# A change to a kernel

A Trainium2 kernel in raw Bass. Each change is traced through the code before it is run; then its result is given, and at the end why.

## The inputs

From the reference program:

~~~python
kernel_name = 'mk_metaformer_d4_conv_nchw384_r4_38385e'
~~~

The reference program's inputs, by name, type and shape:

~~~text
x: float32 [16, 96, 16, 16]
L0_conv_w_large: float32 [96, 1, 13, 13]
L0_conv_w_small: float32 [96, 1, 3, 3]
L0_conv_g_l: float32 [96]
L0_conv_b_l: float32 [96]
L0_conv_m_l: float32 [96]
L0_conv_v_l: float32 [96]
L0_conv_g_s: float32 [96]
L0_conv_b_s: float32 [96]
L0_conv_m_s: float32 [96]
L0_conv_v_s: float32 [96]
L0_conv_g_i: float32 [96]
L0_conv_b_i: float32 [96]
L0_conv_m_i: float32 [96]
L0_conv_v_i: float32 [96]
L0_ffn_gate_w: float32 [96, 4]
L0_ffn_gate_b: float32 [4]
L0_ffn_w1: float32 [4, 96, 384]
L0_ffn_b1: float32 [4, 384]
L0_ffn_w2: float32 [4, 384, 96]
L0_ffn_b2: float32 [4, 96]
L1_conv_Wq: float32 [96, 24]
L1_conv_q_scale: float32 [96]
L1_conv_q_bias: float32 [96]
L1_conv_Wk: float32 [96, 96]
L1_conv_k_scale: float32 [96]
L1_conv_k_bias: float32 [96]
L1_conv_Wv: float32 [192, 96]
L1_conv_v_scale: float32 [192]
L1_conv_v_bias: float32 [192]
L1_conv_Wp: float32 [24, 192]
L1_conv_p_scale: float32 [24]
L1_conv_p_bias: float32 [24]
L1_conv_Wo: float32 [96, 24]
L1_conv_o_scale: float32 [96]
L1_conv_o_bias: float32 [96]
L1_ffn_gate_w: float32 [96, 4]
L1_ffn_gate_b: float32 [4]
L1_ffn_w1: float32 [4, 96, 384]
L1_ffn_b1: float32 [4, 384]
L1_ffn_w2: float32 [4, 384, 96]
L1_ffn_b2: float32 [4, 96]
L2_conv_w_v: float32 [96, 1, 3, 3]
L2_conv_b_v: float32 [96]
L2_conv_w_q: float32 [96, 1, 3, 3]
L2_conv_b_q: float32 [96]
L2_conv_w_k: float32 [96, 1, 3, 3]
L2_conv_b_k: float32 [96]
L2_conv_w_off1: float32 [96, 1, 3, 3]
L2_conv_b_off1: float32 [96]
L2_conv_ln_g: float32 [96]
L2_conv_ln_b: float32 [96]
L2_conv_w_off2: float32 [2, 96]
L2_conv_w_out: float32 [96, 96]
L2_ffn_gate_w: float32 [96, 4]
L2_ffn_gate_b: float32 [4]
L2_ffn_w1: float32 [4, 96, 384]
L2_ffn_b1: float32 [4, 384]
L2_ffn_w2: float32 [4, 384, 96]
L2_ffn_b2: float32 [4, 96]
L3_conv_wq_dw: float32 [96, 1, 3, 3]
L3_conv_wq_bn_g: float32 [96]
L3_conv_wq_bn_b: float32 [96]
L3_conv_wq_bn_m: float32 [96]
L3_conv_wq_bn_v: float32 [96]
L3_conv_wq_pw: float32 [128, 96]
L3_conv_wkv_dw: float32 [96, 1, 3, 3]
L3_conv_wkv_bn_g: float32 [96]
L3_conv_wkv_bn_b: float32 [96]
L3_conv_wkv_bn_m: float32 [96]
L3_conv_wkv_bn_v: float32 [96]
L3_conv_wkv_pw: float32 [256, 96]
L3_conv_wo: float32 [96, 128]
L3_conv_bo: float32 [96]
L3_ffn_W1: float32 [384, 96]
L3_ffn_b1: float32 [384]
L3_ffn_W2: float32 [96, 384]
L3_ffn_b2: float32 [96]
~~~

## The kernel

This version passes the check below. Parts that the changes do not touch are left out, as marked.

~~~python
from contextlib import ExitStack
import numpy as np
import concourse.bass as bass
from concourse import mybir
F32 = mybir.dt.float32
F32R = mybir.dt.float32r
ALU = mybir.AluOpType
ACT = mybir.ActivationFunctionType
AX = mybir.AxisListType
P = 128
C = 96
CB = C + 1
NI = 16
SIDE = 16
PIX = SIDE * SIDE
NT = NI * PIX // P
# ... lines 17 to 19 left out
NG = C // GC
NE, HID = 4, 4 * C
KC = HID // P
# ... lines 23 to 41 left out
def stay_awake(pe, bank, ident, count):
    for _ in range(count):
        pe.matmul(bank[:, 0:P], ident[:, :], ident[:, :], start=True, stop=True)
# ... lines 45 to 68 left out
    def sb(self, name, shape, dtype=F32):
        return self.ctx.enter_context(self.nc.sbuf_tensor(f"{self.tag}_{name}", shape, dtype))
# ... lines 71 to 91 left out
        self.T, self.bank = T, bank
# ... lines 93 to 103 left out
        T, rs, mu = self.T, self.rs, self.mu
# ... lines 105 to 148 left out
def l0_conv(nc, T, A):
    with ExitStack() as ctx:
# ... lines 151 to 153 left out
        xt = s.sb("xt", [P, NG, NI, SIDE])
# ... lines 155 to 163 left out
        mhalf = s.sb("mhalf", [P, 3 * NG])
# ... lines 165 to 170 left out
        tp = [s.psum(f"tp{i}", [P, 512]) for i in range(2)]
# ... lines 172 to 182 left out
        work = WeightWork(s, T, tp[0])
        block = ctx.enter_context(nc.Block())
        @block.sync
        def _(sp):
# ... lines 187 to 189 left out
            sp.dma_start(T["ident"][:, :], A["ident"]).then_inc(ident_in, 16)
# ... lines 191 to 193 left out
        def _(pool):
            pool.memset(mhalf[:, :], -0.5).then_inc(mhalf_set, 1)
            pool.wait_ge(mhalf_set, 1)
            pool.wait_ge(v_eps, 1)
            pool.tensor_tensor(inv[:, :, :], shift[:, :, :], mhalf[:, :].rearrange("p (k g) -> p k g", k=3),
                               ALU.pow).then_inc(bn_pow, 1)
            for h in range(2):
                half = slice(h * SIDE, (h + 1) * SIDE)
                pool.wait_ge(ln_var, h + 1)
                pool.tensor_tensor(rstd[:, half], var[:, half], mhalf[:, 0:SIDE], ALU.pow).then_inc(ln_rstd, 1)
        @block.scalar
        def _(act):
# ... lines 206 to 219 left out
            for g2 in range(NG // 2):
                act.wait_ge(turned, g2 + 1)
                act.activation(xt[:, 2 * g2:2 * g2 + 2, :, :].rearrange("p g i r -> p (g i r)"), tp[g2 % 2][:, :],
# ... lines 223 to 284 left out
        def _(pe):
            ident = T["ident"]
            pe.wait_ge(ident_in, 16)
            pe.wait_ge(xn_done, 2)
            for g2 in range(NG // 2):
                if g2 >= 2:
                    pe.wait_ge(xt_done, g2 - 1)
                for k in range(4):
                    g, h = 2 * g2 + k // 2, k % 2
                    last = pe.transpose(tp[g2 % 2][:, k * P:(k + 1) * P], xn[:, h, GC * g:GC * (g + 1), :]
                                        .rearrange("p c x -> p (c x)"), ident[:, :])
                last.then_inc(turned, 1)
            def conv_group(g):
# ... lines 298 to 303 left out
                for n, r in enumerate(order):
                    d = r - KL // 2
                    lo, hi = max(0, -d), min(SIDE, SIDE - d)
                    last = pe.matmul(out[:, :, lo:hi], full[:, g * KL + r, :, :].rearrange("p c x -> p (c x)"),
                                     xt[:, g, :, lo + d:hi + d], start=(n == 0), stop=(n == KL - 1))
                last.then_inc(conv_done, 1)
            def turn_back(g):
# ... lines 311 to 313 left out
                for h in range(2):
                    last = pe.transpose(bp[g % 2][:, h * P:(h + 1) * P], conv[:, g % 2, h * P:(h + 1) * P],
                                        ident[:, :])
# ... lines 317 to 356 left out
class ExpertFront:
    def __init__(self, nc, ctx):
        s = Scope(nc, ctx, "front")
        self.w1h = s.sb("w1h", [CB, NE * KC, P], F32R)
        self.w1l = s.sb("w1l", [CB, NE * KC, P], F32R)
        self.xn = s.sb("xn", [P, GT, C])
        self.xt = s.sb("xt", [CB, 2, GW])
        self.xh = s.sb("xh", [CB, 2, GW], F32R)
        self.xl = s.sb("xl", [CB, 2, GW], F32R)
        self.stats = s.sb("stats", [P, GT, 6])
        self.mean, self.var, self.rstd, self.mhalf, self.smax = (s.sb(n, [P, GT]) for n in
                                                                 ("mean", "var", "rstd", "mhalf", "smax"))
# ... lines 369 to 372 left out
    def begin(self, s, T, layer, tp, gp):
        self.T, self.tp, self.gp = T, tp, gp
# ... lines 375 to 383 left out
    def pool_rstd(self, pool):
        pool.wait_ge(self.var_done, 1)
        pool.tensor_tensor(self.rstd[:, :], self.var[:, :], self.mhalf[:, :], ALU.pow).then_inc(self.rstd_done, 1)
# ... lines 387 to 401 left out
    def dve_low(self, dve):
        dve.wait_ge(self.xt_done, 1)
        dve.tensor_tensor(self.xl[0:C, 0, :], self.xt[0:C, 0, :], self.xh[0:C, 0, :].bitcast(F32), ALU.subtract
                          ).then_inc(self.xl_done, 1)
    def dve_logits(self, dve, chain):
        dve.wait_ge(self.gates_in, 1)
        gate_logits(dve, chain, self, self.gp.rearrange("p (t e) -> p t e", e=NE), self.logit_done, self.gates_read)
# ... lines 409 to 414 left out
    def act_tokens(self, act):
        act.wait_ge(self.turned, 1)
        act.activation(self.xh[0:C, 0, :], self.tp[0:C, :], ACT.Copy)
        act.activation(self.xt[0:C, 0, :], self.tp[0:C, :], ACT.Copy).then_inc(self.xt_done, 1)
    def pe_turn(self, pe):
        pe.wait_ge(self.xn_done, 1)
        for j in range(GT):
            last = pe.transpose(self.tp[0:C, j * P:(j + 1) * P], self.xn[:, j, :], self.T["ident"][:, :])
        last.then_inc(self.turned, 1)
    def pe_gates(self, pe):
        pe.wait_ge(self.loaded, 64)
        pe.wait_ge(self.xt_done, 1)
        for j in range(GT):
            last = pe.matmul(self.gp[:, j * NE:(j + 1) * NE], self.xt[:, 0, j * P:(j + 1) * P], self.gw[:, :],
                             start=True, stop=True)
        last.then_inc(self.gates_in, 1)
def token_moments(dve, chain, N, lo, hi, eps):
    part = slice(lo, hi)
    d, m, v, st = N.diff[:, part], N.mean[:, part], N.var[:, part], N.stats[:, part, :]
# ... lines 434 to 440 left out
class ThirdFront:
    def __init__(self, nc, ctx):
# ... lines 443 to 447 left out
        self.diff, self.mean, self.var, self.rstd, self.mhalf = (s.sb(n, [P, NT]) for n in
                                                                 ("diff", "mean", "var", "rstd", "mhalf"))
    def begin(self, s, T, tp, bank):
        self.T, self.tp = T, tp
        self.consts, self.var_done, self.rstd_done, self.xn_done, self.turned, self.step = (
            s.sem(f"next_{n}") for n in ("consts", "var_done", "rstd_done", "xn_done", "turned", "step"))
        return self
    def make_diag(self, eng, w):
        shape = [C, KS * KS, C]
        return eng.tensor_tensor(self.diag[:, w, :, :], self.T["ident"][0:C, 0:C].unsqueeze(1).broadcast_to(shape),
                                 self.T["l2_taps"][:, w, :].unsqueeze(2).broadcast_to(shape), ALU.mult)
    def pool_weights(self, pool):
        pool.memset(self.mhalf[:, :], -0.5).then_inc(self.consts, 1)
        pool.memset(self.xp[:, :, :, :], 0.0).then_inc(self.consts, 1)
        pool.wait_ge(self.consts, 2)
        for w in (2, 1, 0):
            ins = self.make_diag(pool, w)
        ins.then_inc(self.consts, 1)
        pool.wait_ge(self.consts, 3)
    def pool_rstd(self, pool):
        pool.wait_ge(self.var_done, 1)
        pool.tensor_tensor(self.rstd[:, 0:8], self.var[:, 0:8], self.mhalf[:, 0:8], ALU.pow
# ... lines 470 to 483 left out
    def pe_turn(self, pe):
        pe.wait_ge(self.xn_done, 1)
        for t in range(4):
            ins = pe.transpose(self.tp[0:C, t * P:(t + 1) * P], self.xn[:, 0, t, :], self.T["ident"][:, :])
# ... lines 488 to 490 left out
    def act_tokens(self, act):
        act.wait_ge(self.consts, 2)
        act.wait_ge(self.turned, 1)
        act.activation(self.xp[:, 0, :, :].rearrange("c (i y) x -> c i y x", i=2)[:, :, 1:SIDE + 1, 1:SIDE + 1],
                       self.tp[0:C, :].rearrange("c (i y x) -> c i y x", i=2, x=SIDE), ACT.Copy)
class FourthFront:
    def __init__(self, nc, ctx):
# ... lines 498 to 505 left out
        self.diff, self.mean, self.var, self.rstd, self.mhalf = (s.sb(n, [P, NT]) for n in
                                                                 ("diff", "mean", "var", "rstd", "mhalf"))
    def begin(self, s, T, tp, bank):
        self.T, self.tp, self.bank = T, tp, bank
        (self.consts, self.var_done, self.rstd_done, self.xn_done, self.turned, self.folded, self.vw_in, self.step) = (
            s.sem(f"next_{n}") for n in ("consts", "var_done", "rstd_done", "xn_done", "turned", "folded", "vw_in",
                                         "step"))
        return self
    def pool_weights(self, pool):
# ... lines 515 to 517 left out
        chain = Chain(pool, self.consts)
        pool.memset(self.mhalf[:, :], -0.5)
        chain.sync(pool.memset(self.xp[:, :, :, :], 0.0))
        chain.sync(pool.tensor_scalar(shift[:, :], bn[:, 3, :], BN_EPS, None, ALU.add))
        chain.sync(pool.tensor_tensor(inv[:, :], shift[:, :], self.mhalf[0:C, 0:2], ALU.pow))
# ... lines 523 to 530 left out
    def pool_rstd(self, pool):
        pool.wait_ge(self.var_done, 1)
        pool.tensor_tensor(self.rstd[:, 0:8], self.var[:, 0:8], self.mhalf[:, 0:8], ALU.pow
# ... lines 534 to 549 left out
    def pe_turn(self, pe):
        pe.wait_ge(self.xn_done, 1)
        for t in range(2):
            ins = pe.transpose(self.tp[0:C, t * P:(t + 1) * P], self.xn[:, 0, t, :], self.T["ident"][:, :])
# ... lines 554 to 559 left out
    def act_tokens(self, act):
        act.wait_ge(self.folded, 1)
        act.wait_ge(self.turned, 1)
        act.activation(self.xp[:, 0, 1:SIDE + 1, 1:SIDE + 1],
                       self.tp[0:C, 0:PIX].rearrange("c (y x) -> c y x", x=SIDE), ACT.Copy)
def moe(nc, T, A, layer, follow=None):
    w1, w2, gw, b2 = T["moe"][layer]
    X, ident, F = T["X"], T["ident"], T["front"]
    w1h, w1l, xn, xt, xh, xl, gate = F.w1h, F.w1l, F.xn, F.xt, F.xh, F.xl, F.gate
    STEPS = NT // GT
    UPS = 4
    with ExitStack() as ctx:
        s = Scope(nc, ctx, f"moe{layer}")
        hid = s.sb("hid", [P, NE * KC, GW])
        up = [s.psum(f"up{i}", [P, 512]) for i in range(UPS)]
        tp = s.psum("tp", [P, 512])
        gp = s.psum("gp", [P, 512])
        dn = [s.psum(f"dn{i}", [P, 512]) for i in range(2)]
        scores = gp[:, 0:GT * NE]
        names = ("consts", "var_done", "rstd_done", "logit_done", "exp_done", "dve_step", "xn_done", "turned",
                 "xt_done", "xl_done", "gates_in", "gates_read", "up_done", "hid_done", "down_done", "added")
        (consts, var_done, rstd_done, logit_done, exp_done, dve_step, xn_done, turned, xt_done, xl_done, gates_in,
         gates_read, up_done, hid_done, down_done, added) = (s.sem(n) for n in names)
        if layer == 0:
            F.begin(s, T, 0, tp, scores)
        if follow:
            follow.begin(s, T, tp, gp)
# ... lines 587 to 606 left out
        def _(pool):
            if layer == 0:
                pool.memset(F.mhalf[:, :], -0.5)
                pool.memset(F.euler[:, :], float(np.e)).then_inc(consts, 1)
                pool.wait_ge(consts, 1)
                pool.memset(xt[C:CB, :, :], 1.0).then_inc(consts, 1)
                pool.wait_ge(consts, 2)
# ... lines 614 to 617 left out
            def rstd_of(g):
                pool.wait_ge(var_done, g)
                pool.tensor_tensor(F.rstd[:, :], F.var[:, :], F.mhalf[:, :], ALU.pow).then_inc(rstd_done, 1)
# ... lines 621 to 631 left out
        def _(dve):
# ... lines 633 to 642 left out
            def low_of(g, p):
                wait(dve, xt_done, g)
                dve.tensor_tensor(xl[0:C, p, :], xt[0:C, p, :], xh[0:C, p, :].bitcast(F32), ALU.subtract
# ... lines 646 to 702 left out
        def _(act):
            def gelus(g, e):
                for k in range(KC):
                    n = e * KC + k
                    if k == 0:
                        wait(act, down_done, NE * (g - 1) + e + 1)
                    wait(act, up_done, NE * KC * g + n + 1)
                    act.activation(hid[:, n, :], up[n % UPS][:, :], ACT.Gelu).then_inc(hid_done, 1)
            def turned_out(g, p):
                wait(act, turned, g)
                act.activation(xh[0:C, p, :], tp[0:C, :], ACT.Copy)
                act.activation(xt[0:C, p, :], tp[0:C, :], ACT.Copy).then_inc(xt_done, 1)
            if layer == 0:
                act.wait_ge(consts, 2)
                act.activation(xh[C:CB, :, :], xt[C:CB, :, :], ACT.Copy)
                act.activation(xl[C:CB, :, :], xt[C:CB, :, :], ACT.Copy, scale=0.0)
# ... lines 719 to 722 left out
            gelus(0, 0)
            def step(g, p, last):
                gelus(g, 1)
                gelus(g, 2)
                if not last:
                    turned_out(g + 1, 1 - p)
                gelus(g, 3)
                if not last:
                    gelus(g + 1, 0)
# ... lines 732 to 735 left out
        def _(pe):
            def turn(g):
                wait(pe, xn_done, g)
                wait(pe, xt_done, g - 1)
                for j in range(GT):
                    last = pe.transpose(tp[0:C, j * P:(j + 1) * P], xn[:, j, :], ident[:, :])
                last.then_inc(turned, 1)
            def gates(g, p):
                wait(pe, xt_done, g)
                wait(pe, gates_read, g - 1)
                for j in range(GT):
                    last = pe.matmul(scores[:, j * NE:(j + 1) * NE], xt[:, p, j * P:(j + 1) * P], gw[:, :],
                                     start=True, stop=True)
                last.then_inc(gates_in, 1)
            def ups(g, p, e):
                if e == 0:
                    wait(pe, xl_done, g)
                for k in range(KC):
                    n = e * KC + k
                    wait(pe, hid_done, NE * KC * g + n - UPS + 1)
                    bank = up[n % UPS][:, :]
# ... lines 757 to 768 left out
            def step(g, p, last):
                for e in range(1, NE):
# ... lines 771 to 782 left out
                    if e == NE - 2 and not last:
                        turn(g + 1)
# ... lines 785 to 795 left out
            if follow:
                stay_awake(pe, up[0], ident, 11)
def l1_attention(nc, T, A):
    X, ident = T["X"], T["ident"]
# ... lines 800 to 804 left out
    with ExitStack() as ctx:
# ... lines 806 to 831 left out
        mhalf = s.sb("mhalf", [P, NT])
# ... lines 833 to 837 left out
        names = ("consts", "vs_ones", "w_scaled", "w2_in", "w2_done", "sel_done", "w_high", "w_low", "var_done",
# ... lines 839 to 841 left out
        S = {n: s.sem(n) for n in names}
        F = T["front"].begin(s, T, 1, m1, m1[:, 0:GT * NE])
# ... lines 844 to 852 left out
        def _(pool):
            pool.memset(mhalf[:, :], -0.5).then_inc(S["consts"], 1)
            pool.memset(vs[:, :, :, :], 1.0).then_inc(S["vs_ones"], 1)
            pool.wait_ge(S["consts"], 1)
            def rstd_of(n, part):
                pool.wait_ge(S["var_done"], n + 1)
                pool.tensor_tensor(rstd[:, part], var[:, part], mhalf[:, part], ALU.pow).then_inc(S["rstd_done"], 1)
# ... lines 860 to 1078 left out
        def _(pe):
# ... lines 1080 to 1085 left out
            def turn_tokens(b):
# ... lines 1087 to 1089 left out
                for t in range(2):
                    last = pe.transpose(m3[:, t * P:(t + 1) * P], xn[:, b % 2, t, :], ident[:, :])
# ... lines 1092 to 1157 left out
            def turn_heads(b):
                wait(pe, S["ro_done"], b + 1)
                wait(pe, S["unit_done"], min(3 * (b + 3) + 2, 3 * NB))
                for a in range(2):
                    for t in range(2):
                        last = pe.transpose(m2[0:C, a * PIX + t * P:a * PIX + (t + 1) * P],
                                            ro[:, t, a * C:(a + 1) * C], ident[:, :])
                last.then_inc(S["ht_in"], 1)
            def turn_maxima(b):
# ... lines 1167 to 1169 left out
                for t in range(2):
                    last = pe.transpose(m3[:, t * P:(t + 1) * P], nmax[:, t, :, :].rearrange("p r n -> p (r n)"),
                                        ident[:, :])
# ... lines 1173 to 1223 left out
            stay_awake(pe, sc_ps[0], ident, 6)
# ... lines 1225 to 1234 left out
def l2_conv(nc, T, A):
    X, ident = T["X"], T["ident"]
# ... lines 1237 to 1242 left out
    B = T["third"]
    diag, xn, xp, stats, diff, mean, var, rstd, mhalf = (B.diag, B.xn, B.xp, B.stats, B.diff, B.mean, B.var, B.rstd,
                                                         B.mhalf)
    with ExitStack() as ctx:
# ... lines 1247 to 1251 left out
        on = s.sb("on", [P, C])
# ... lines 1253 to 1261 left out
        at = s.sb("at", [BLK, 2, N3, KPIX])
# ... lines 1263 to 1268 left out
        tp, qp, ky, fp, vp, vb, mix0, mix1 = (s.psum(n, [P, 512]) for n in
                                              ("tp", "qp", "ky", "fp", "vp", "vb", "mix0", "mix1"))
# ... lines 1271 to 1278 left out
        S = {n: s.sem(n) for n in names}
        F = T["front"].begin(s, T, 2, tp, tp[:, 0:GT * NE])
# ... lines 1281 to 1286 left out
        def _(pool):
            def rstd_of(n):
                part = slice(*BATCHES[n])
                pool.wait_ge(S["var_done"], n)
                pool.tensor_tensor(rstd[:, part], var[:, part], mhalf[:, part], ALU.pow).then_inc(S["rstd_done"], 1)
            def offsets_rstd(p):
                pool.wait_ge(S["ovar_done"], p + 1)
                pool.tensor_tensor(orstd[:, :], ovar[:, :], mhalf[:, 0:1], ALU.pow).then_inc(S["orstd_done"], 1)
# ... lines 1295 to 1325 left out
        def _(dve):
            chain = Chain(dve, S["dve_step"])
            def sums(lo, hi):
                for t in range(lo, hi):
                    last = dve.bn_stats(stats[:, t, :], X[:, t, :])
                return last
            def moments(st, d, m, v, eps):
                dve.tensor_tensor(d, st[:, :, 1], st[:, :, 4], ALU.subtract)
                dve.tensor_tensor(m, st[:, :, 1], st[:, :, 4], ALU.add)
                chain.sync(dve.tensor_tensor(v, st[:, :, 2], st[:, :, 5], ALU.add))
                dve.scalar_tensor_tensor(out=d, in0=d, scalar=0.25, in1=d, op0=ALU.mult, op1=ALU.mult)
                dve.tensor_scalar(m, m, 0.5, None, ALU.mult)
                chain.sync(dve.tensor_scalar(v, v, 1.0 / C, eps, ALU.mult, ALU.add))
                chain.sync(dve.tensor_tensor(v, v, d, ALU.add))
            def token_moments(n):
                part = slice(*BATCHES[n])
                moments(stats[:, part, :], diff[:, part], mean[:, part], var[:, part], 1e-6)
# ... lines 1343 to 1351 left out
            def offset_moments(p):
                wait(dve, S["on_in"], p + 1)
                chain.sync(dve.bn_stats(ostats[:, 0, :], on_ps))
                moments(ostats[:, :, :], odiff[:, :], omean[:, :], ovar[:, :], L2_LN_EPS)
# ... lines 1356 to 1390 left out
            for p in range(NP + 2):
# ... lines 1392 to 1414 left out
                if p in (0, 2):
                    chain.sync(sums(*BATCHES[1 + p // 2]))
# ... lines 1417 to 1426 left out
        def _(act):
            def tokens_out(p):
# ... lines 1429 to 1431 left out
                act.activation(images(p)[:, :, 1:SIDE + 1, 1:SIDE + 1],
                               tp[0:C, :].rearrange("c (i y x) -> c i y x", i=2, x=SIDE), ACT.Copy
# ... lines 1434 to 1448 left out
            def queries_out(p):
                wait(act, S["q_in"], p + 1)
                wait(act, S["at_in"], 2 * (p - 1))
                act.activation(q[:, p % 2, :, :].rearrange("c i n -> c (i n)"), qp[0:C, :], ACT.Identity,
# ... lines 1453 to 1507 left out
        def _(pe):
            def turn(p):
                wait(pe, S["xn_done"], p + 1)
                wait(pe, S["xp_done"], p)
                for t in range(4):
                    ins = pe.transpose(tp[0:C, t * P:(t + 1) * P], xn[:, p % 2, t, :], ident[:, :])
                ins.then_inc(S["turned"], 1)
# ... lines 1515 to 1530 left out
            def conv_queries(p, lo, hi):
                if lo == 0:
                    wait(pe, S["q_out"], p)
                ins = conv(qp[0:C, :], 0, p, 1, lo, hi)
                if hi == TAPS:
                    ins.then_inc(S["q_in"], 1)
            def turn_offsets(p):
                wait(pe, S["off_out"], p + 1)
                pe.transpose(on_ps, off[:, :], ident[0:C, 0:C]).then_inc(S["on_in"], 1)
            def turn_back(p):
                wait(pe, S["on_done"], p + 1)
                pe.transpose(og_ps, on[:, :], ident[:, :]).then_inc(S["og_in"], 1)
# ... lines 1543 to 1547 left out
            def turn_values(p):
                wait(pe, S["val_done"], p + 1)
                wait(pe, S["vt_out"], p)
                for t in range(4):
                    row = PAD * (t // 2) + SIDE // 2 * (t % 2)
                    v = val[:, p % 2, row:row + SIDE // 2, :].rearrange("c y x -> c (y x)")
                    ins = pe.transpose(vp[:, t * C:(t + 1) * C], v, ident[0:C, 0:C])
# ... lines 1555 to 1592 left out
            for p in range(NP + 1):
# ... lines 1594 to 1623 left out
                if live(p + 1):
                    turn(p + 1)
# ... lines 1626 to 1629 left out
            stay_awake(pe, qp, ident, 6)
# ... lines 1631 to 1634 left out
GI = NI // QG
TG = GI * PIX // P
QB, Q_EPS = 128.0, 1e-5
def variances(dve, chain, N, lo, hi):
    part = slice(lo, hi)
    d, m, v, st = N["diff"][:, part], N["mean"][:, part], N["var"][:, part], N["stats"][:, part, :]
# ... lines 1641 to 1647 left out
def normalise_tile(eng, N, out, X, n):
    return eng.tensor_scalar(out, X[:, n, :], N["mean"][:, n:n + 1], N["rstd"][:, n:n + 1], ALU.subtract, ALU.mult)
def l3_conv(nc, T, A):
    X, ident = T["X"], T["ident"]
    TAPS = KS * KS
    VW = INNER + INNER + C
    FIRST, SECOND = 8, 16
    with ExitStack() as ctx:
        s = Scope(nc, ctx, "l3c")
        taps, bn, wq, wkv, wvt, wo, bo, mask = (T[f"l3_{n}"] for n in
                                                ("taps", "bn", "wq", "wkv", "wvt", "wo", "bo", "mask"))
        B = T["fourth"]
        shift, wqt, cq, xn, xp, stats, diff, mean, var, rstd, mhalf = (
            B.shift, B.wqt, B.cq, B.xn, B.xp, B.stats, B.diff, B.mean, B.var, B.rstd, B.mhalf)
        ones = s.sb("ones", [P, P])
        minus = s.sb("minus", [P, P])
        ykv = s.sb("ykv", [C, 2, PIX])
        q = s.sb("q", [INNER, 2, PIX])
        kv, m0 = T["l3_kv"], T["l3_m0"]
        prod = s.sb("prod", [P, 2, INNER])
        dv = s.sb("dv", [P, 2, 2, INNER])
        dsum = s.sb("dsum", [P, NI, 2, L3H])
        dtot = s.sb("dtot", [P, 1])
        ktv = s.sb("ktv", [INNER, INNER])
        zt = s.sb("zt", [INNER, PIX])
        tp, qp, qt, kv0, kv1, pp, zp, yp = (s.psum(n, [P, 512]) for n in
                                            ("tp", "qp", "qt", "kv0", "kv1", "pp", "zp", "yp"))
        names = ("consts", "bias_done", "tap_done",
                 "var_done", "rstd_done", "dve_step", "xn_done", "turned", "xp_done", "ykv_done", "q_in", "q_out",
                 "qt_in", "qt_out", "d_done", "dv_done", "kv_in", "kv_out", "ktv_in", "ktv_out", "z_in", "zt_out",
                 "y_in", "y_out", "tot_done", "m0_in", "first_var", "first_rstd")
        S = {n: s.sem(n) for n in names}
        block = ctx.enter_context(nc.Block())
        def live(b):
# ... lines 1682 to 1687 stand in the diff
                pool.tensor_tensor(rstd[:, part], var[:, part], mhalf[:, part], ALU.pow).then_inc(S["rstd_done"], 1)
            def add_bias(b):
                wait(pool, S["xn_done"], b + 1)
                x = X[:, 2 * b:2 * b + 2, :]
                pool.tensor_tensor(x, x, bo[:, :].unsqueeze(1).broadcast_to([P, 2, C]), ALU.add
                                   ).then_inc(S["bias_done"], 1)
            def diagonal_values(b):
                wait(pool, S["d_done"], b + 1)
                wait(pool, S["kv_out"], b + 1)
                wait(pool, S["z_in"], b - 1)
                pool.tensor_tensor(dv[:, b % 2, :, :].rearrange("p t (h d) -> p t h d", d=L3D),
                                   kv[:, 2 * b:2 * b + 2, INNER:2 * INNER].rearrange("p t (h d) -> p t h d", d=L3D),
                                   dsum[:, b, :, :].unsqueeze(3).broadcast_to([P, 2, L3H, L3D]), ALU.mult
                                   ).then_inc(S["dv_done"], 1)
            for st in range(-3, NI):
                if live(st + 3):
                    add_bias(st + 3)
                if st == 0:
                    rstd_of(1, slice(FIRST, SECOND))
                if st == 3:
# ... lines 1708 to 1716 stand in the diff
        @block.vector
        def _(dve):
            chain = Chain(dve, S["dve_step"])
            def ln_stats(lo, hi):
                for t in range(lo, hi):
                    last = dve.bn_stats(stats[:, t, :], X[:, t, :])
                chain.sync(last)
                part = slice(lo, hi)
                d, m, v, n = diff[:, part], mean[:, part], var[:, part], stats[:, part, :]
                dve.tensor_tensor(d, n[:, :, 1], n[:, :, 4], ALU.subtract)
                dve.tensor_tensor(m, n[:, :, 1], n[:, :, 4], ALU.add)
                chain.sync(dve.tensor_tensor(v, n[:, :, 2], n[:, :, 5], ALU.add))
                dve.scalar_tensor_tensor(out=d, in0=d, scalar=0.25, in1=d, op0=ALU.mult, op1=ALU.mult)
                dve.tensor_scalar(m, m, 0.5, None, ALU.mult)
                chain.sync(dve.tensor_scalar(v, v, 1.0 / C, 1e-6, ALU.mult, ALU.add))
                chain.sync(dve.tensor_tensor(v, v, d, ALU.add))
                dve.sem_inc(S["var_done"], 1)
            def ln_apply(b):
                wait(dve, S["rstd_done"], (2 * b >= FIRST) + (2 * b >= SECOND))
                wait(dve, S["turned"], b - 1)
                for t in range(2):
                    n = 2 * b + t
                    last = dve.tensor_scalar(xn[:, b % 2, t, :], X[:, n, :], mean[:, n:n + 1], rstd[:, n:n + 1],
                                             ALU.subtract, ALU.mult)
                last.then_inc(S["xn_done"], 1)
            def diagonal(b):
                wait(dve, S["qt_in"], b + 1)
                wait(dve, S["kv_out"], b + 1)
                chain.sync(dve.tensor_tensor(prod[:, :, :], qt[:, 0:2 * INNER].rearrange("p (t c) -> p t c", t=2),
# ... lines 1746 to 1772 left out
            N = T["norm"]
# ... lines 1774 to 1777 left out
            for st in range(-2, NI + 2):
# ... lines 1779 to 1786 left out
                if st == -1:
                    dve.tensor_scalar(minus[:, :], ident[:, :], -1.0, None, ALU.mult).then_inc(S["consts"], 1)
# ... lines 1789 to 1798 left out
                if st == NI:
                    dve.wait_ge(S["m0_in"], 1)
                    chain.sync(dve.tensor_scalar(m0[:, :], tp[:, 0:1], L3_SCALE, None, ALU.mult))
                    dve.wait_ge(S["bias_done"], NI)
                    dve.wait_ge(S["y_out"], NI - 1)
                    add_m0(0, TG)
                    for n in range(TG):
                        last = dve.bn_stats(N["stats"][:, n, :], X[:, n, :])
                    chain.sync(last)
                    variances(dve, chain, N, 0, TG)
# ... lines 1809 to 1812 left out
            for n in range(TG):
                normalise_tile(dve, N, N["xn"][:, 0, n, :], X, n)
        @block.scalar
        def _(act):
            def tokens_out(b):
# ... lines 1818 to 1820 left out
                act.activation(xp[:, b % 2, 1:SIDE + 1, 1:SIDE + 1],
                               tp[0:C, 0:PIX].rearrange("c (y x) -> c y x", x=SIDE), ACT.Copy
# ... lines 1823 to 1828 left out
            def queries_out(b):
# ... lines 1830 to 1832 left out
                act.activation(q[:, b % 2, :], qp[:, 0:PIX], ACT.Identity, bias=cq[:, 0:1]).then_inc(S["q_out"], 1)
# ... lines 1834 to 1855 left out
        def _(pe):
            def turn(b):
                wait(pe, S["xn_done"], b + 1)
                wait(pe, S["xp_done"], b)
                for t in range(2):
                    ins = pe.transpose(tp[0:C, t * P:(t + 1) * P], xn[:, b % 2, t, :], ident[:, :])
                ins.then_inc(S["turned"], 1)
            def conv_q(b):
                wait(pe, S["xp_done"], b + 1)
                wait(pe, S["q_out"], b)
                o = qp[:, 0:PIX].rearrange("c (y x) -> c y x", x=SIDE)
# ... lines 1867 to 1871 left out
            def turn_queries(b):
                wait(pe, S["q_out"], b + 1)
                wait(pe, S["qt_out"], b)
                for t in range(2):
                    ins = pe.transpose(qt[:, t * INNER:(t + 1) * INNER], q[:, b % 2, t * P:(t + 1) * P], ident[:, :])
# ... lines 1877 to 1890 left out
            def heads(b):
                wait(pe, S["ktv_out"], b + 1)
                wait(pe, S["dv_done"], b + 1)
                wait(pe, S["consts"], 1)
                wait(pe, S["zt_out"], b)
                pe.matmul(zp[:, 0:PIX], ktv[:, :], q[:, b % 2, :], start=True, stop=False)
                for t in range(2):
                    ins = pe.matmul(zp[:, t * P:(t + 1) * P], dv[:, b % 2, t, :], minus[:, :], start=False,
                                    stop=(t == 1))
                ins.then_inc(S["z_in"], 1)
            def project(b):
                wait(pe, S["zt_out"], b + 1)
                wait(pe, S["y_out"], b)
                for t in range(2):
                    ins = pe.matmul(yp[:, t * C:(t + 1) * C], zt[:, t * P:(t + 1) * P], wo[:, :], start=True, stop=True)
                ins.then_inc(S["y_in"], 1)
            pe.sem_inc(S["turned"], 1)
            for st in range(-2, NI + 1):
                if live(st):
                    keys_values(st)
                if live(st + 2) and st + 2 > 0:
                    turn(st + 2)
                if live(st):
                    turn_queries(st)
                if live(st - 1):
                    heads(st - 1)
                if live(st + 1):
                    conv_q(st + 1)
                if live(st):
                    keys_by_values(st)
                if live(st - 1):
                    project(st - 1)
                if st == NI - 1:
# ... lines 1924 to 1929 stand in the diff
    MS = 2 * KC
    UPS = 3
    QT = QG * TG
    with ExitStack() as ctx:
        s = Scope(nc, ctx, "l3f")
        w1, w2, b2 = T["l3_w1"], T["l3_w2"], T["l3_b2"]
        inv_qb = s.sb("inv_qb", [2, P])
# ... lines 1937 to 1943 stand in the diff
        bmax = s.sb("bmax", [P, 2])
        top = s.sb("top", [2, 1])
        tops = s.sb("tops", [2, 2])
        gsum = s.sb("gsum", [P, 2])
        over = s.sb("over", [P, 2])
        under = s.sb("under", [P, 2])
        gam = s.sb("gam", [P, 2])
        tp = [s.psum(f"tp{i}", [P, 512]) for i in range(2)]
        dn = [s.psum(f"dn{i}", [P, 512]) for i in range(2)]
        up = [s.psum(f"up{i}", [P, 512]) for i in range(UPS)]
        gp = s.psum("gp", [P, 512])
        names = ("consts", "scaled", "x_done", "var_done", "pow_done", "rstd_done", "dve_step", "xn_done", "turned",
                 "xt_done", "up_in", "up_max", "up_out", "max_done", "max_in", "top_done", "top_in", "gam_done",
                 "gam_new", "clipped", "hid_done", "down_in", "y_read", "y_done", "stored0", "stored1", "tail")
        S = {n: s.sem(n) for n in names}
        block = ctx.enter_context(nc.Block())
        LIM = float(np.float32(QB - Q_EPS))
        TB = TOKS - 512
        BATCHES = ((TG, 2 * TG), (2 * TG, 3 * TG), (3 * TG, QT))
        @block.sync
        def _(sp):
            sp.dma_start(out[:, QT:NT, :], X[:, QT:NT, :]).then_inc(S["tail"], 16)
            for g in range(QG):
                sp.wait_ge(S["y_done"], g + 1)
                sp.dma_start(out[:, TG * g:TG * (g + 1), :], y[:, g % 2, :, :]).then_inc(S[f"stored{g % 2}"], 16)
            sp.wait_ge(S["tail"], 16)
            sp.wait_ge(S["stored0"], 16 * ((QG + 1) // 2))
            sp.wait_ge(S["stored1"], 16 * (QG // 2))
        @block.gpsimd
        def _(pool):
            def add_term(g):
                wait(pool, S["scaled"], min(g, 2))
                x = X[:, TG * g:TG * (g + 1), :]
                pool.tensor_tensor(x, x, kv[:, TG * g:TG * (g + 1), VW], ALU.add).then_inc(S["x_done"], 1)
            def rstd_of(n):
                part = slice(*BATCHES[n])
                wait(pool, S["var_done"], n + 1)
                pool.tensor_tensor(N["rstd"][:, part], N["var"][:, part], N["mhalf"][:, part], ALU.pow
                                   ).then_inc(S["pow_done"], 1)
                wait(pool, S["pow_done"], n + 1)
                pool.tensor_tensor(N["shift"][:, part], N["shift"][:, part], N["rstd"][:, part], ALU.mult
# ... lines 1985 to 1993 left out
        def _(dve):
            chain = Chain(dve, S["dve_step"])
            def sums(n):
                lo, hi = BATCHES[n]
                wait(dve, S["x_done"], hi // TG - 1)
                for n in range(lo, hi):
                    last = dve.bn_stats(N["stats"][:, n, :], X[:, n, :])
                chain.sync(last)
            def moments(n):
                lo, hi = BATCHES[n]
                variances(dve, chain, N, lo, hi)
                dve.tensor_scalar(N["shift"][:, lo:hi], N["mean"][:, lo:hi], -1.0, None, ALU.mult
                                  ).then_inc(S["var_done"], 1)
            def up_maxima(g, ms):
                for m in ms:
                    wait(dve, S["up_in"], MS * g + m + 1)
                    dve.tensor_reduce(amax[:, m:m + 1], up[m % UPS][:, 0:(512, TB)[m % 2]], AX.X, ALU.max,
                                      apply_absolute_value=True).then_inc(S["up_max"], 1)
            def up_maximum(g):
                wait(dve, S["up_max"], MS * (g + 1))
# ... lines 2014 to 2018 left out
                    ins = dve.tensor_tensor(y[:, g % 2, lo:lo + n, :],
                                            dn[h][:, 0:n * C].rearrange("p (t c) -> p t c", c=C),
                                            b2[:, :].unsqueeze(1).broadcast_to([P, n, C]), ALU.add)
                chain.sync(ins)
                dve.sem_inc(S["y_read"], 1)
                yf = y[:, g % 2, :, :].rearrange("p t c -> p (t c)")
                chain.sync(dve.tensor_reduce(bmax[:, 1:2], yf, AX.X, ALU.max, apply_absolute_value=True))
            def factors(f):
                wait(dve, S["max_in"], f + 1)
                chain.sync(dve.tensor_reduce(top[:, :], gp[0:2, 0:P], AX.X, ALU.max))
                chain.sync(dve.tensor_scalar(tops[:, :], ident[0:2, 0:2], top[:, 0:1], None, ALU.mult))
                dve.sem_inc(S["top_done"], 1)
                wait(dve, S["top_in"], f + 1)
                chain.sync(dve.tensor_scalar(gsum[:, :], gp[:, P:P + 2], Q_EPS / QB, None, ALU.add))
                dve.sem_inc(S["gam_done"], 1)
                wait(dve, S["hid_done"], KC * min(f, QG))
                dve.tensor_scalar(over[:, :], gsum[:, :], LIM, None, ALU.mult)
                dve.tensor_scalar(under[:, :], gsum[:, :], -LIM, None, ALU.mult)
                chain.sync(dve.reciprocal(gam[:, :], gsum[:, :]))
                dve.sem_inc(S["gam_new"], 1)
            def clip(g):
                wait(dve, S["up_out"], MS * (g + 1))
                for k in range(KC):
                    h = hid[:, g % 2, k, :]
                    dve.tensor_scalar(h, h, over[:, 0:1], under[:, 0:1], ALU.min, ALU.max
                                      ).then_inc(S["clipped"], 1)
            def add_results(g):
                yf = y[:, g % 2, :, :].rearrange("p t c -> p (t c)")
                x = X[:, TG * g:TG * (g + 1), :].rearrange("p t c -> p (t c)")
# ... lines 2048 to 2065 stand in the diff
                if i >= 1:
                    results(i - 1)
                if i + 1 < QG:
                    up_maxima(i + 1, range(UPS, MS))
                    up_maximum(i + 1)
                dve.sem_inc(S["max_done"], 1)
                if i >= 2:
                    add_results(i - 2)
                if i == 0:
                    sums(2)
                factors(i + 1)
                if i + 1 < QG:
                    clip(i + 1)
                if i == 0:
                    moments(2)
            results(QG - 1)
            dve.sem_inc(S["max_done"], 1)
            add_results(QG - 2)
            factors(QG + 1)
            add_results(QG - 1)
        @block.scalar
        def _(act):
            def scale_term(lo, hi):
                term = kv[:, TG * lo:TG * hi, VW]
                act.activation(term, term, ACT.Identity, scale=m0[:, 0:1]).then_inc(S["scaled"], 1)
            def normalise(g):
                wait(act, S["rstd_done"], min(g, 3))
                wait(act, S["turned"], g - 1)
                for j in range(TG):
                    n = TG * g + j
                    ins = act.activation(xn[:, g % 2, j, :], X[:, n, :], ACT.Identity, scale=N["rstd"][:, n:n + 1],
                                         bias=N["shift"][:, n:n + 1])
                ins.then_inc(S["xn_done"], 1)
            def tokens_out(g):
                wait(act, S["turned"], g + 1)
                wait(act, S["up_in"], MS * (g - 1))
                act.activation(xt[0:C, g % 2, 0:512], tp[0][0:C, :], ACT.Copy)
                act.activation(xt[0:C, g % 2, 512:TOKS], tp[1][0:C, 0:TB], ACT.Copy).then_inc(S["xt_done"], 1)
            def ups_out(g):
                for m in range(MS):
                    wait(act, S["up_max"], MS * g + m + 1)
                    k, lo, n = m // 2, 512 * (m % 2), (512, TB)[m % 2]
                    act.activation(hid[:, g % 2, k, lo:lo + n], up[m % UPS][:, 0:n], ACT.Copy
                                   ).then_inc(S["up_out"], 1)
            def gelus(g):
                wait(act, S["gam_new"], g + 1)
                for k in range(KC):
                    wait(act, S["clipped"], KC * g + k + 1)
                    h = hid[:, g % 2, k, :]
                    act.activation(h, h, ACT.Gelu, scale=gam[:, 0:1]).then_inc(S["hid_done"], 1)
            scale_term(1, 2)
            tokens_out(0)
# ... lines 2118 to 2125 stand in the diff
                if i + 2 < QG:
                    tokens_out(i + 2)
                gelus(i + 1)
                if i + 3 < QG:
                    normalise(i + 3)
        @block.tensor
        def _(pe):
            def top_in(f):
                wait(pe, S["max_done"], f + 1)
                wait(pe, S["gam_done"], f)
                pe.matmul(gp[0:2, 0:P], bmax[:, :], ident[:, :], start=True, stop=True).then_inc(S["max_in"], 1)
            def top_out(f):
                wait(pe, S["top_done"], f + 1)
                pe.matmul(gp[:, P:P + 2], inv_qb[:, :], tops[:, :], start=True, stop=True).then_inc(S["top_in"], 1)
            def turn(g):
                wait(pe, S["xn_done"], g)
                wait(pe, S["xt_done"], g)
                for j in range(TG):
                    ins = pe.transpose(tp[j // 4][0:C, (j % 4) * P:(j % 4 + 1) * P], xn[:, g % 2, j, :], ident[:, :])
                ins.then_inc(S["turned"], 1)
            def ups(g):
                wait(pe, S["xt_done"], g + 1)
                for m in range(MS):
                    wait(pe, S["up_out"], MS * g + m - UPS + 1)
                    k, lo, n = m // 2, 512 * (m % 2), (512, TB)[m % 2]
                    pe.matmul(up[m % UPS][:, 0:n], w1[:, k * P:(k + 1) * P], xt[:, g % 2, lo:lo + n],
                              start=True, stop=True).then_inc(S["up_in"], 1)
            def downs(g, k):
                if k == 0:
                    wait(pe, S["y_read"], g)
                wait(pe, S["hid_done"], KC * g + k + 1)
                for j in range(TG):
                    ins = pe.matmul(dn[j // 4][:, (j % 4) * C:(j % 4 + 1) * C],
                                    hid[:, g % 2, k, j * P:(j + 1) * P], w2[:, k, :],
                                    start=(k == 0 and j % 4 == 0),
                                    stop=(k == KC - 1 and j in (3, TG - 1)))
                if k == KC - 1:
                    ins.then_inc(S["down_in"], 1)
# ... lines 2164 to 2175 stand in the diff
                top_in(i + 1)
                downs(i, 1)
                top_out(i + 1)
                downs(i, 2)
            top_in(QG + 1)
            top_out(QG + 1)
def build(nc, A, out):
    with ExitStack() as ctx:
        s = Scope(nc, ctx, "all")
        T = {"X": s.sb("X", [P, NT, C]), "ident": s.sb("ident", [P, P])}
        T["scratch"] = nc.dram_tensor("conv_scratch", [NT * P, C], F32).ap()
        T["moe"] = [(s.sb(f"w1_{n}", [CB, NE * KC, P]), s.sb(f"w2_{n}", [P, NE * KC, C]),
                     s.sb(f"gw_{n}", [CB, NE]), s.sb(f"b2_{n}", [P, NE, C])) for n in range(3)]
        for name in LATE:
            shape = list(A[name].shape)
            T[name] = s.sb(name, [C, 2 * INNER + C] if name == "l3_wkv" else shape)
        T["late_in"] = s.sem("late_in")
        T["stored"] = [s.sem(f"stored{h}") for h in range(2)]
        T["reread"] = [s.sem(f"reread{h}") for h in range(2)]
        T["moe_in"] = [s.sem(f"moe_in{n}") for n in range(3)]
        before = nc.snapshot_sems()
        l0_conv(nc, T, A)
        T["front"] = ExpertFront(nc, ctx)
        moe(nc, T, A, 0)
        l1_attention(nc, T, A)
        with ExitStack() as third:
            T["third"] = ThirdFront(nc, third)
            moe(nc, T, A, 1, T["third"])
            nc.clear_and_free_semaphores(nc.allocated_since(before))
            nc.all_engine_barrier()
            l2_conv(nc, T, A)
        T["fourth"] = FourthFront(nc, ctx)
        moe(nc, T, A, 2, T["fourth"])
        with ExitStack() as ctx3:
            s3 = Scope(nc, ctx3, "l3")
            T["l3_kv"], T["l3_m0"] = s3.sb("kv", [P, NT, 2 * INNER + C]), s3.sb("m0", [P, 1])
# ... lines 2212 to 2217 stand in the diff
    f = np.float32
    v = {k: np.asarray(a) for k, a in v.items()}
    x = v["x"]
    A = {"ident": np.eye(P, dtype=f)}
    A["x_rows"] = np.ascontiguousarray(
        np.transpose(x.reshape(2, 8, C, SIDE, SIDE), (1, 3, 0, 4, 2)).reshape(P, NT, C))
    def band(w):
        k = w.shape[-1]
        out = np.zeros((GC, SIDE, NG, k, SIDE), f)
        wg = w.reshape(NG, GC, k, k)
        for xi in range(SIDE):
            for xo in range(SIDE):
                d = xi - xo + k // 2
                if 0 <= d < k:
                    out[:, xi, :, :, xo] = np.transpose(wg[:, :, :, d], (1, 0, 2))
        return out.reshape(P, NG, k, SIDE)
    A["band"] = band(v["L0_conv_w_large"])
    A["band_s"] = band(v["L0_conv_w_small"])
    bn = np.stack([np.stack([v[f"L0_conv_{a}_{b}"] for b in "lsi"]) for a in "gbmv"])
    bn = np.transpose(bn.reshape(4, 3, NG, GC), (3, 0, 1, 2))
    A["bn"] = np.ascontiguousarray(np.repeat(bn, SIDE, axis=0))
    A["eye"] = np.tile(np.eye(SIDE, dtype=f), (GC, 1))
    A["own"] = np.repeat(np.eye(GC, dtype=f), SIDE, axis=0)
    for n in range(3):
        g = lambda name: v[f"L{n}_ffn_{name}"]
        w1 = np.concatenate([np.transpose(g("w1"), (1, 0, 2)).reshape(C, NE * HID), g("b1").reshape(1, -1)])
        A[f"w1_{n}"] = w1.reshape(CB, NE * KC, P)
        A[f"w2_{n}"] = np.ascontiguousarray(
            np.transpose(g("w2").reshape(NE * KC, P, C), (1, 0, 2)))
        A[f"gw_{n}"] = np.concatenate([g("gate_w"), g("gate_b").reshape(1, -1)])
# ... lines 2248 to 2294 left out
    px, py = np.arange(P) % SIDE, np.arange(P) // SIDE
# ... lines 2296 to 2321 left out
~~~

## The check

Each version is built for the chip and then run in the instruction-level simulator with its race detector on. The run must end, and the outputs must be finite and agree with the reference within bounds. A version can fail by a data race, a semaphore race, a deadlock, NaN or inf, wrong values, a read of memory that it has not written, or a refusal by the build. The simulator fills memory that was never written with NaN and refuses most reads of bytes that still belong to an earlier tile. The race detector takes semaphore waits and drains, with what follows from them, as order. Queue order serves between TensorE's matmuls and transposes, except in the row-tile case below; on another engine it does not order a compute instruction's write after an earlier compute instruction's read, whatever the distance. It also counts as data races, when nothing orders them, two engines on one PSUM bank and 32-partition quadrant, reads included; two matmuls from different row tiles of one tiling mode into one bank and quadrant; and two Pool instructions in which different Q7 cores both read or both write the same 16 partitions, the cores being counted from each operand's start partition. A wait on an engine's compute instruction covers its earlier compute instructions. Most reads of SBUF or PSUM bytes last written under another tensor's name are refused, padding included.

## Change 1, to the kernel above

~~~diff
--- before.py
+++ after.py
@@ -1682,6 +1682,7 @@
             return 0 <= b < NI
         @block.gpsimd
         def _(pool):
+            N = T["norm"]
             pool.memset(ones[:, :], 1.0)
             def rstd_of(n, part):
                 pool.wait_ge(S["var_done"], n)
@@ -1708,9 +1709,11 @@
                     rstd_of(2, slice(SECOND, NT))
                 if live(st):
                     diagonal_values(st)
-            N = T["norm"]
-            pool.memset(N["mhalf"][:, :], -0.5).then_inc(S["consts"], 1)
-            pool.wait_ge(S["consts"], 2)
+                if st == 4:
+                    pool.memset(N["mhalf"][:, :], -0.5).then_inc(S["consts"], 1)
+                    pool.wait_ge(S["consts"], 2)
+                    pool.memset(T["l3_xt"][C:CB, :, :], 1.0).then_inc(S["consts"], 1)
+                    pool.wait_ge(S["consts"], 3)
             pool.wait_ge(S["first_var"], 1)
             pool.tensor_tensor(N["rstd"][:, 0:TG], N["var"][:, 0:TG], N["mhalf"][:, 0:TG], ALU.pow
                                ).then_inc(S["first_rstd"], 1)
@@ -1924,6 +1927,7 @@
                     pe.wait_ge(S["tot_done"], 1)
                     pe.wait_ge(S["xp_done"], NI)
                     pe.matmul(tp[:, 0:1], ones[:, :], dtot[:, :], start=True, stop=True).then_inc(S["m0_in"], 1)
+            stay_awake(pe, qp, ident, 20)
 def l3_ffn(nc, T, A, out):
     X, ident = T["X"], T["ident"]
     TOKS = TG * P
@@ -1937,7 +1941,7 @@
         N = T["norm"]
         kv, m0, xn = T["l3_kv"], T["l3_m0"], N["xn"]
         VW = slice(2 * INNER, 2 * INNER + C)
-        xt = s.sb("xt", [CB, 2, TOKS])
+        xt = T["l3_xt"]
         hid = s.sb("hid", [P, 2, KC, TOKS])
         y = s.sb("y", [P, 2, TG, C])
         amax = s.sb("amax", [P, 2 * KC])
@@ -2048,18 +2052,18 @@
                 chain.sync(dve.tensor_scalar(yf, yf, over[:, 1:2], under[:, 1:2], ALU.min, ALU.max))
                 dve.scalar_tensor_tensor(out=yf, in0=yf, scalar=gam[:, 1:2], in1=x, op0=ALU.mult, op1=ALU.add
                                          ).then_inc(S["y_done"], 1)
-            dve.memset(inv_qb[:, :], 1.0 / QB)
-            dve.memset(xt[C:CB, :, :], 1.0).then_inc(S["consts"], 1)
+            dve.memset(inv_qb[:, :], 1.0 / QB).then_inc(S["consts"], 1)
             chain.sync(dve.memset(bmax[:, :], 0.0))
             sums(0)
             moments(0)
-            up_maxima(0, range(MS))
+            up_maxima(0, range(UPS))
+            sums(1)
+            moments(1)
+            up_maxima(0, range(UPS, MS))
             up_maximum(0)
             dve.sem_inc(S["max_done"], 1)
-            sums(1)
             factors(0)
             clip(0)
-            moments(1)
             for i in range(QG):
                 if i + 1 < QG:
                     up_maxima(i + 1, range(UPS))
@@ -2118,8 +2122,8 @@
             scale_term(2, QG)
             ups_out(0)
             normalise(1)
+            gelus(0)
             tokens_out(1)
-            gelus(0)
             normalise(2)
             for i in range(QG - 1):
                 ups_out(i + 1)
@@ -2164,12 +2168,14 @@
             turn(0)
             pe.wait_ge(S["consts"], 1)
             ups(0)
-            turn(1)
+            stay_awake(pe, gp, ident, 6)
             top_in(0)
             top_out(0)
+            turn(1)
             for i in range(QG):
                 if i + 1 < QG:
                     ups(i + 1)
+                    stay_awake(pe, tp[1], ident, 4)
                 if i + 2 < QG:
                     turn(i + 2)
                 downs(i, 0)
@@ -2212,6 +2218,7 @@
             T["norm"] = {"xn": s3.sb("xn", [P, 2, TG, C]), "stats": s3.sb("stats", [P, QG * TG, 6])}
             for name in ("diff", "mean", "var", "rstd", "mhalf", "shift"):
                 T["norm"][name] = s3.sb(name, [P, QG * TG])
+            T["l3_xt"] = s3.sb("xt", [CB, 2, TG * P])
             l3_conv(nc, T, A)
             l3_ffn(nc, T, A, out)
 def layouts(v):
~~~

### Trace

1. The hunks in order.
- l3c pool: `N = T["norm"]` moves to the top.
- l3c pool: the `N["mhalf"]` memset and its wait move into the trip `st == 4`. A memset of `T["l3_xt"][C:CB]` is added, with a third `consts` increment and a wait for 3.
- l3c PE: `stay_awake(pe, qp, ident, 20)` after the `st` loop writes `qp[:, 0:128]`.
- l3f: `xt` becomes `T["l3_xt"]`.
- l3f DVE: the `xt` memset goes and `consts` is incremented by the `inv_qb` memset. `sums(1)` and `moments(1)` move between `up_maxima(0, 0..2)` and `up_maxima(0, 3..5)`.
- l3f ACT: `gelus(0)` goes before `tokens_out(1)`.
- l3f PE: six matmuls on `gp` after `ups(0)`; `turn(1)` moves after `top_out(0)`; four matmuls on `tp[1]` after each `ups(i + 1)`.
- build: `T["l3_xt"]` is allocated in `s3`.

2. Sizes. The omitted QG must fit `GI = NI // QG`, four or more groups, a tail `QT:NT`, and `TB = TOKS - 512`. QG = 5 gives GI = 3, TG = 6, QT = 30, TOKS = 768, TB = 256. KC = 3, so MS = 6. These values are used below.

3. Space. `xt` takes 2·768·4 = 6144 B per partition. In l3f it only moves from one live scope to another, so that total stays. In l3c it is new: is that the peak now? The l3c scope holds ones 512, minus 512, ykv 2048, q 2048, prod 1024, dv 2048, ktv 512, zt 1024, and dsum of 128·L3H, with INNER = 128: about 10 to 11 KiB, so near 17 KiB with `xt`. The l3f scope holds hid 18432 and y 4608 plus small tensors beside the same `xt`, near 29 KiB. l3f remains the larger, and it has not grown.

4. `consts` in l3c. DVE increments once, with the `minus` memory write at `st == -1`. PE's `heads` waits for 1. Can the pool's earlier increment meet that wait before `minus` is written? At st = 4 the pool first runs `diagonal_values(4)`, which has `wait(pool, S["d_done"], b + 1)`, that is 5. DVE reaches `diagonal(4)` after its trip -1, and the wait covers earlier DVE instructions. So the first increment is always DVE's; the pool's make 2 and 3. The wait for 2 needs DVE plus mhalf, the wait for 3 the xt memset too. Both closed, with no cycle: neither wait depends on anything later.

5. The Q7 cores. The new memset starts at partition 96 and covers one partition. Counted from its start, core 0 writes in partitions 96 to 111, where core 6 writes for full-height instructions. The Trainium skill's GPSIMD page says consecutive Pool instructions are no barrier between cores. The instruction before is the mhalf memset, followed by `pool.wait_ge(S["consts"], 2)`, which also covers `diagonal_values(4)` and `add_bias(7)`. Afterwards comes `pool.wait_ge(S["consts"], 3)`, before `add_bias(8)`. Both sides are ordered. Start 96, SBUF, fp32 memset: a legal operand.

6. Reader of `N["mhalf"]`: the `first_rstd` pow comes after both waits. The name `N` is bound before the trip that uses it. The memset region belongs to `s3`, allocated after the moe block ended; in l3c no printed line touches `xt` otherwise.

7. Reader of the ones row: `ups(0)` reads `xt[:, 0, 0:512]` and `xt[:, 0, 512:768]`, 97 partitions. Rows 0 to 95 come from `tokens_out(0)` through `xt_done`; row 96 was written for both slots in the preceding block, under the same tensor object, and the pool waited for it before that block ended. `w1` is untouched. `pe.wait_ge(S["consts"], 1)` in l3f now has the `inv_qb` memset behind it, which is what `top_out` reads. Nothing printed waits for 2 there.

8. `stay_awake` on `qp`. The last reader of `qp` is `queries_out(15)` on ACT, which increments `q_out` to 16. PE's `turn_queries(15)` has `wait(pe, S["q_out"], b + 1)` = 16, in trip st = 15. The trip st = 16 runs only heads(15) and project(15). `conv_q` does not run after b = 15. The twenty matmuls therefore follow the last read, and nobody reads the result. The output is [128, 128] fp32, within one bank; ident is [128, 128] in SBUF.

9. `stay_awake` on `gp` after `ups(0)`. No engine has read `gp` in this block yet: the first DVE read is behind `max_in`, incremented by `top_in(0)`, which comes later on PE. Both use K = 128, one row tile, so queue order serves. `top_out(0)` has K = 2, possibly another row tile: does it follow the dummies by more than queue order? It waits for `top_done`, which DVE raises after `max_in` = 1, covering the earlier PE work. Closed.

10. `stay_awake` on `tp[1]`. ACT reads `tp[1]` in the second activation of `tokens_out`, which carries `xt_done`. Trip i = 0: `ups(1)` waits `xt_done` for 2, so `tokens_out(1)` has finished. Then the dummies, then `turn(2)`. Trip i = 2: `ups(3)` waits for 4. Trip i = 3: `ups(4)` waits for 5, the last. Trip 4 has none. The transposes for group i + 2 come after the dummies, so no live data is overwritten. No accumulation group is open in that bank; `dn` has its own banks, so cleared written-bits hurt nothing.

11. DVE reorder. `sums(1)` waits `x_done` for 18//6 - 1 = 2. Can that stall while others need DVE? `add_term(2)` needs `scaled` = 2, which ACT gives in `scale_term(2, QG)`, after `tokens_out(0)` (needs only `turned` = 1) and before `ups_out(0)`. The pool's order is left out in lines 1985 to 1993. `rstd_of(0)` ahead of `add_term(2)` would need `var_done` = 1, already given; `rstd_of(1)` could not stand ahead of it, because the old code had `sums(1)` before `moments(1)` as well. So 2 arrives. Meanwhile PE's m = 3 waits `up_out` for 1, and ACT's m = 0 waits `up_max` for 1, both supplied before `sums(1)`.

12. `moments(1)` writes columns 12 to 17 of the statistics and of `shift`. The pool may be working on `rstd_of(0)`, columns 6 to 11: disjoint. `chain.sync(last)` precedes the variances. `var_done` reaches 2 only on the shift write, and `rstd_of(1)` waits for 2. `amax` columns 0 to 2 are untouched in between, and `up_maximum(0)` waits `up_max` for 6.

13. ACT and PE reorder together. ACT: ups_out(0), normalise(1), gelus(0), tokens_out(1), normalise(2). `gelus(0)` needs `gam_new` = 1, from `factors(0)`, needing `max_in` and `top_in`. PE: ups(0), dummies, top_in(0), top_out(0), which need only DVE's `max_done` and `top_done`. `clip(0)` needs `up_out` = 6, done before `gelus(0)`. Then `turn(1)` needs `xn_done` = 1 and `xt_done` = 1, both earlier; `tokens_out(1)` gets `turned` = 2 and `ups(1)` gets `xt_done` = 2. DVE by then sits in `up_maxima(1, 0..2)` at `up_in` = 7, fed by `ups(1)`. No cycle. Had only one queue been reordered, ACT in `tokens_out(1)` and PE in `top_in(0)` would still need checking; here both agree.

14. Next trip: `turn(2)` needs `xn_done` = 2 from `normalise(2)`, which needs `rstd_done` = 2, now possible early. `tokens_out(2)` needs `turned` = 3 and `up_in` = 6. `factors(1)` waits `hid_done` for 3 before rewriting `gam`, so `gelus(0)` has read it. `gelus(0)` works on hid slot 0 and `ups_out(1)` on slot 1. `normalise(3)` waits `turned` for 2, so xn slot 1 is free. Middle and last trips follow the loop bodies, unchanged apart from the dummies on `tp[1]`.

15. Weighing. No fault was found. The riskiest new access is the pool memset of partition 96, enclosed by the waits for `consts` 2 and 3; next the dummies on `tp[1]`, closed by `wait(pe, S["xt_done"], g + 1)` in `ups`. The remaining doubt is the unprinted pool order in l3f and left-out uses of `consts`. The forecast is a pass.

Verdict before the run: it passes the check (chance of passing: 91 in 100).

### Result

The version passed the check.

## Why change 1 passed

A near version failed with a data race:

~~~text
RaceCondition: Serialization hazard (Pool instruction with Q7 core 6 writing SBUF partitions 96-111 then Pool instruction with Q7 core 0 writing SBUF partitions 96-111): the earlier instruction is Pool instruction #205 and engine Pool is only synchronized with Pool instructions through #199 when the current instruction issues; two Q7 cores both reading, or both writing, the same 16 SBUF partitions at the same time can corrupt data and hang the Pool engine (seen on trn2 hardware). Make the Pool engine wait for the earlier instruction's completion before it issues the current one.
Earlier instruction:
[cut]
~~~

From that version to this one:

~~~diff
--- before.py
+++ after.py
@@ -1711,7 +1711,8 @@
                     diagonal_values(st)
                 if st == 4:
-                    pool.memset(N["mhalf"][:, :], -0.5)
+                    pool.memset(N["mhalf"][:, :], -0.5).then_inc(S["consts"], 1)
+                    pool.wait_ge(S["consts"], 2)
                     pool.memset(T["l3_xt"][C:CB, :, :], 1.0).then_inc(S["consts"], 1)
-                    pool.wait_ge(S["consts"], 2)
+                    pool.wait_ge(S["consts"], 3)
             pool.wait_ge(S["first_var"], 1)
             pool.tensor_tensor(N["rstd"][:, 0:TG], N["var"][:, 0:TG], N["mhalf"][:, 0:TG], ALU.pow
~~~

The easiest place to break is the new `pool.memset(T["l3_xt"][C:CB, :, :], 1.0)`. Its operand starts at partition 96. The Q7 cores are counted from the operand's start, so core 0 writes partitions 96 to 111. In a Pool instruction that starts at partition 0 and covers all 128, core 6 writes those partitions. The rule comes from the check's statement and the message: two cores must not write the same 16 partitions unordered. The Trainium skill's GPSIMD page adds that consecutive Pool instructions are no barrier between cores.

The near version issued the `N["mhalf"]` memset without an increment and the `l3_xt` memset right after it. The message names core 6, then core 0, both writing 96-111, with Pool synchronized only through #199 while the earlier instruction is #205. Its text is cut; #205 is likely the `mhalf` memset.

The passing version puts `.then_inc(S["consts"], 1)` on that memset and `pool.wait_ge(S["consts"], 2)` before the next. DVE's single increment comes first, so 2 requires the `mhalf` memset, and the wait covers the earlier Pool work of that trip, `diagonal_values(4)` and `add_bias(7)`. The wait for 3 then holds back `add_bias(8)`. The chip was not run.

The trace in hindsight. The forecast was right. Step 5 decided it: it counted core 0 against core 6 on partitions 96 to 111 and closed both sides with the waits for 2 and 3. Step 4 supports it by showing that DVE's increment comes first, so 2 cannot be met without the `mhalf` memset. Step 4 rests on the left-out calls of `diagonal` in the DVE loop, and step 11 on the left-out Pool order in the last block. QG = 5 in step 2 is inferred from printed expressions. The result settles the doubts of step 15 for the simulator: the Pool order and the left-out uses of `consts` caused no failure.

To carry over. When a Pool instruction starting at a non-zero partition is placed behind a full-height one, count the Q7 cores from each start and look for a Pool wait that covers the earlier instruction, or an explicit drain, before it, and again before the next full-height instruction.
